# A change to a kernel

A Trainium2 kernel in raw Bass. Each change is traced through the code before it is run; then its result is given, and at the end why.

## The inputs

From the reference program:

~~~python
kernel_name = 'mk_adaln_d1_jaxref_r4_3e8f2e'
~~~

The reference program's inputs, by name, type and shape:

~~~text
L0_attn_x: float32 [4, 512, 512]
L0_attn_Wxproj: float32 [257, 512]
L0_attn_Winproj: float32 [128, 512]
L0_attn_Woutproj: float32 [512, 128]
L0_attn_conv_w: float32 [512, 1, 4]
L0_attn_conv_b: float32 [512]
L0_attn_A_log: float32 [128]
L0_attn_D: float32 [512]
L0_ffn_w_router: float32 [2, 512]
L0_ffn_w_fc: float32 [2, 2048, 512]
L0_ffn_w_proj: float32 [2, 512, 2048]
L0_c: float32 [4, 512]
L0_wmod: float32 [512, 3072]
~~~

## The kernel

This version passes the check below. Parts that the changes do not touch are left out, as marked.

~~~python
import concourse.bass as bass
from concourse import mybir
import numpy as np
from contextlib import ExitStack
F32 = mybir.dt.float32
F32R = mybir.dt.float32r
I32 = mybir.dt.int32
U32 = mybir.dt.uint32
ALU = mybir.AluOpType
ACT = mybir.ActivationFunctionType
P = 128
NB = 4
L = 512
DM = 512
S = 128
TAPS = 4
PAD = TAPS - 1
HID = 2048
NE = 2
TOK = NB * L
KT = DM // P
TJ = L // P
TILE = 256
SUB = TILE // P
NT = TOK // TILE + 1
ROWS = NT * TILE
HB = 256
NHB = HID // HB
HM = HB // P
CH = 8
ROW = DM + 8
XRING = 3
FIRST = 2
RING = 4
MODW = 3 * DM + 8
EPS = 1e-5
NO_TOKEN = 2 * TOK - 1
class Steps:
    def __init__(self, eng, sem):
        self.eng, self.sem, self.n = eng, sem, 0
    def mark(self, ins):
        ins.then_inc(self.sem, 1)
        self.n += 1
        return self.n
    def settle(self):
        self.eng.wait_ge(self.sem, self.n)
    def link(self, ins):
        self.mark(ins)
        self.settle()
def wait(eng, sem, count):
    if isinstance(count, int) and count <= 0:
        return
    eng.wait_ge(sem, count)
def build(nc, x, cT, wmod, wx, win, wout, conv_w, conv_b, A_log, Dvec, w_router, wffn, out):
    with ExitStack() as ctx:
        base = (nc.sbuf_base + 63) // 64 * 64
        def at(name, shape, dt, offset):
            return nc.alloc_sbuf_tensor_at(name, shape, dt, offset=base + offset)
        def sem(name):
            return ctx.enter_context(nc.semaphore(name))
        def psum(name):
            return ctx.enter_context(nc.psum_tensor(name, [P, 512], F32))
        CHB = CH * 512 * 4
# ... lines 64 to 66 left out
        XSB = KT * ROWS * 4
        o_acc = o_xs + 2 * XSB
        AB = HM * TILE * 4
# ... lines 70 to 89 left out
        def take(name, shape, dt=F32):
            o = cur[0]
            cur[0] += (int(np.prod(shape[1:])) * 4 + 31) // 32 * 32
            assert cur[0] <= o_const, cur[0] - o_const
            return at(name, shape, dt, o)
        x_in = take("x_in", [P, XRING, TJ, DM])
        u = take("u", [P, L])
# ... lines 97 to 101 left out
        Bu = take("Bu", [P, L])
        hs = take("hs", [P, L])
        hT = take("hT", [P, KT, L + PAD])
        o_xc = cur[0]
        xc = take("xc", [P, 2, KT, L])
        diag = take("diag", [P, NB, KT, P])
        woutg = take("woutg", [P, NB, DM])
        o_bc = cur[0]
        assert o_bc + (NB - 1) * MODW * 4 >= o_acc + FIRST * SUB * DM * 4
        bc = take("bc", [P, NB, MODW])
        wx_sb = take("wx_sb", [P, KT, 2 * S + 1])
# ... lines 113 to 124 left out
        def const(name, shape, dt=F32):
            o = cur[0]
            cur[0] += (int(np.prod(shape[1:])) * 4 + 31) // 32 * 32
            assert cur[0] <= top, cur[0] - top
            return at(name, shape, dt, o)
        ident = const("ident", [P, P])
        before = const("before", [P, P])
# ... lines 132 to 182 left out
        bank = [psum(f"bank{i}") for i in range(8)]
        pT = bank[0:2]
        pB, pC, pD, pX = bank[2:6]
        pR = bank[6:8]
        hP = bank[0:2]
        yP = bank[2:4]
        xP = bank[4:6]
        ga_dram = nc.dram_tensor("ga_rows", [NB, DM], F32, kind="Internal").ap()
        gb_dram = nc.dram_tensor("gb_rows", [NB, DM], F32, kind="Internal").ap()
        mod_dram = nc.dram_tensor("mod_rows", [NB, MODW], F32, kind="Internal").ap()
        rows_dram = nc.dram_tensor("sorted_tokens", [ROWS, DM], F32, kind="Internal").ap()
        res_dram = nc.dram_tensor("sorted_residuals", [ROWS, ROW], F32, kind="Internal").ap()
# ... lines 195 to 217 left out
        s_mm = sem("mod_row_done")
        s_mr = sem("mod_row_ready")
        s_g5 = sem("gb_row_copied")
        s_wdb = sem("delta_weights_ready")
        s_Dga = sem("D_ga_ready")
        s_diag = sem("diagonals_ready")
        s_wd = sem("router_difference_ready")
        s_wg = sem("out_weights_ready")
# ... lines 226 to 234 left out
        s_zT = sem("zT_done")
        s_hT = sem("hT_ready")
        s_y0 = sem("last_tap_ready")
        s_cv = sem("conv_done")
# ... lines 239 to 244 left out
        s_lw = sem("log_ready")
        s_dl = sem("delta_ready")
        s_dA = sem("decay_ready")
        s_bu = sem("Bu_ready")
        s_hm = sem("state_ready")
        s_y = sem("mixer_output_done")
        s_x2 = sem("x2_ready")
        s_ve2 = sem("expert_stats_ready")
        s_l2 = sem("expert_ln_step")
# ... lines 254 to 265 left out
        s_pf = sem("prefix_counts_done")
        s_rk = sem("ranks_ready")
        s_pos = sem("positions_ready")
        s_tid = sem("token_numbers_ready")
        s_n0 = sem("count_ready")
        s_first = sem("early_count_ready")
        s_dve = sem("dve_steps")
        s_xt = sem("sorted_transposed")
        s_xhi = sem("sorted_hi_ready")
        s_xlo = sem("sorted_lo_ready")
        s_whi = sem("weights_hi_ready")
        s_wlo = sem("weights_lo_ready")
        s_h = [sem(f"h_done{m}") for m in range(HM)]
        s_relu = [sem(f"relu_ready{m}") for m in range(HM)]
        s_q = [sem(f"twice_h_ready{m}") for m in range(HM)]
        s_ah = [sem(f"a_hi_ready{m}") for m in range(HM)]
        s_af = [sem(f"a_full_ready{m}") for m in range(HM)]
        s_al2 = [sem(f"a_lo_ready{m}") for m in range(HM)]
        s_yy = [sem(f"y_done{s}") for s in range(SUB)]
        s_au = [sem("a_used0"), s_yy[SUB - 1]]
        s_yu = [sem(f"y_used{s}") for s in range(SUB)]
        s_fin = sem("final_steps")
        s_or = [sem(f"out_row_ready{s}") for s in range(SUB)]
        EARLY = {1: (0, 1, 2), 2: (3, 4, 5), 3: (6, 7)}
        DVE_H2 = (2, 3)
        def h2_by_pool(b):
            return [j for j in range(TJ) if not (b == NB - 1 and j in DVE_H2)]
        def z2_by_act(b):
            return [j for j in range(TJ) if not (b == NB - 1 and j in DVE_H2)]
        def next_rows(t):
            return (t, t + 1) if t == FIRST else (t + 1,) if FIRST < t < NT - 1 else ()
        def split_after(t):
            return range(FIRST) if t == FIRST else (t - 1,) if t > FIRST else ()
        def out_bank(b, j):
            return pT[j % 2] if b == NB - 1 and j >= 2 else pR[j % 2]
        block = ctx.enter_context(nc.Block())
        @block.sync
        def _(sp):
            def load_wmod(n, row):
                sp.dma_start(wm[n][:, :, :], wmod[row]).then_inc(s_wm[n], 16)
            def load_x(b):
                wait(sp, s_x2, TJ * (b - XRING + 1))
                sp.dma_start(x_in[:, b % XRING], x[b]).then_inc(s_x[b], 16)
            def load_rows(tiles):
                for t in tiles:
                    sp.dma_start(sorted_rows[:, SUB * t:SUB * t + SUB],
                                 rows_dram[TILE * t:TILE * t + TILE].rearrange("(s p) d -> p s d", p=P)).then_inc(s_xs[t], 16)
            sp.dma_start(c_sb[:, :], cT).then_inc(s_c, 16)
            load_wmod(0, 1)
            load_x(0)
            load_wmod(1, 0)
            for dst, src in ((cw[:, :, :], conv_w), (cb[:, :], conv_b), (Dv[:, :], Dvec), (Al[:, :], A_log)):
                sp.dma_start(dst, src).then_inc(s_small, 16)
            load_wmod(2, 2)
            for dst, src in ((wx_sb[:, :, :], wx), (win_sb[:, :, :], win), (wout_sb[:, :], wout)):
                sp.dma_start(dst, src).then_inc(s_wt, 16)
            load_x(1)
            load_wmod(3, 4)
            sp.dma_start(wr[:, :, :].rearrange("p e d -> p (e d)"),
                         w_router.rearrange("e d -> (e d)").partition_broadcast(P)).then_inc(s_wr, 16)
            load_x(2)
            load_wmod(4, 3)
            load_wmod(5, 5)
            sp.wait_ge(s_mr, 3)
            sp.dma_start(ga_dram, modrow[:, 2, :]).then_inc(s_md, 16)
            sp.wait_ge(s_md, 16)
            for b in range(NB):
                sp.dma_start(ga_bc[:, b, :], ga_dram[b].partition_broadcast(P)).then_inc(s_gbc, 16)
            load_x(3)
            sp.wait_ge(s_mr, 5)
            sp.dma_start(mod_dram, packed[:, :]).then_inc(s_md, 16)
            sp.wait_ge(s_md, 32)
            for b in range(NB):
                sp.dma_start(bc[:, b, :], mod_dram[b].partition_broadcast(P)).then_inc(s_bc[b], 16)
            sp.wait_ge(s_mr, 6)
            sp.dma_start(gb_dram, modrow[:, 3, :]).then_inc(s_md, 16)
            sp.wait_ge(s_md, 48)
            for i in range(2):
                sp.dma_start(raw[:, 4 * i:4 * i + 4], wffn[0][:, 4 * i:4 * i + 4]).then_inc(s_raw[i], 16)
            sp.wait_ge(s_x2, TJ * NB)
            sp.wait_ge(s_first, 1)
            early_rows = sp.value_load(firstI[0:1, 0:1], min_val=0, max_val=(NB - 1) * L)
            with sp.If(early_rows > FIRST * TILE - 1):
                sp.wait_ge(s_sc1, 16 * (NB - 1) * TJ)
            with sp.Else():
                sp.wait_ge(s_sc1, 16 * (NB * TJ + SUB))
            load_rows(range(FIRST))
            for i in range(2):
                sp.wait_ge(s_whi, 4 * i + 4)
                sp.wait_ge(s_wlo, 4 * i + 4)
                sp.dma_start(raw[:, 4 * i:4 * i + 4], wffn[1, :, 4 * i:4 * i + 4]).then_inc(s_raw[i], 16)
            sp.wait_ge(s_sc1, 16 * (NB * TJ + SUB))
            load_rows(range(FIRST, NT))
            with sp.Fori(2, NHB) as hb:
                for i in range(2):
# ... lines 361 to 372 left out
        def _(pool):
# ... lines 374 to 388 left out
            for b in range(NB):
                pool.tensor_tensor(woutg[:, b, :], wout_sb[:, :], ga_bc[:, b, :], ALU.mult).then_inc(s_wg, 1)
            pool.memset(res[:, :, :, DM:ROW], 0.0).then_inc(s_pad, 1)
            pool.wait_ge(s_pad, 1)
            def low(hb, c):
                pool.wait_ge(s_whi, CH * hb + c + 1)
                pool.tensor_tensor(Wlo[:, hb % 2, c, :], raw[:, c, :], Whi[:, hb % 2, c, :].bitcast(F32),
                                   ALU.subtract).then_inc(s_wlo, 1)
            for b in range(NB):
# ... lines 398 to 409 left out
                for j in range(TJ):
                    if b == NB - 1 and j in DVE_H2:
                        pool.wait_ge(s_h2d, DVE_H2.index(j) + 1)
                    pool.indirect_dma_start(out=rows_dram, out_offset=bass.IndirectOffsetOnAxis(ap=posI[:, j:j + 1], axis=0),
# ... lines 414 to 431 left out
            def gather_gb(t):
                for s in range(SUB):
                    pool.wait_ge(s_rr[t % RING][s], 16 * (t // RING + 1))
                    wait(pool, s_or[s], t - RING + 1)
                    pool.indirect_dma_start(out=gb_row[t % RING][s][:, :], out_offset=None, in_=gb_dram,
                                            in_offset=bass.IndirectOffsetOnAxis(
                                                ap=res_row[t % RING][s][:, DM + 2:DM + 3].bitcast(I32), axis=0)).then_inc(s_gr[t % RING][s], 16)
# ... lines 439 to 441 left out
            for t in range(NT):
                for s in range(SUB):
                    pool.wait_ge(s_or[s], t + 1)
                    pool.indirect_dma_start(out=out, out_offset=bass.IndirectOffsetOnAxis(
                                                ap=res_row[t % RING][s][:, DM + 1:DM + 2].bitcast(I32), axis=0),
                                            in_=acc[:, SUB * t + s, :], in_offset=None, bounds_check=TOK - 1,
                                            oob_is_err=False).then_inc(s_out[t % RING][s], 16)
                if t + RING - 1 < NT:
                    gather_gb(t + RING - 1)
# ... lines 451 to 454 left out
        def _(act):
            def stats1(b):
                act.wait_ge(s_x[b], 16)
                wait(act, s_rs, b)
                act.wait_ge(s_zT, KT * b)
                for j in range(TJ):
                    act.activation(z[:, j, :], x_in[:, b % XRING, j, :], ACT.Identity, scale=-1.0 / DM,
                                   accum_out=nmean[:, j:j + 1]).then_inc(s_nmean, 1)
                for j in range(TJ):
                    act.wait_ge(s_nmean, TJ * (b - 2) + j + 1)
                    act.activation(z[:, j, :], x_in[:, b % XRING, j, :], ACT.Square, bias=nmean[:, j:j + 1],
                                   accum_out=sumsq[:, j:j + 1]).then_inc(s_sumsq, 1)
            def guess1(b):
                if b < 2:
                    act.wait_ge(s_zz, b + 1)
                    act.activation(lnv[:, :], ve[:, :], ACT.Ln).then_inc(s_l0, 1)
                else:
                    act.wait_ge(s_sumsq, TJ * (b - 1))
                    act.activation(lnv[:, :], sumsq[:, :], ACT.Ln, bias=eps_col[:, 0:1], scale=1.0 / DM).then_inc(s_l0, 1)
                act.wait_ge(s_l0, b + 1)
                act.activation(r0[:, :], lnv[:, :], ACT.Exp, scale=-0.5).then_inc(s_r0, 1)
            def normalize1(b):
                act.wait_ge(s_rs, b + 1)
                wait(act, s_zT, KT * b)
                for j in range(TJ):
                    act.activation(z[:, j, :], x_in[:, b % XRING, j, :], ACT.Identity, bias=nm[:, j:j + 1],
                                   scale=rs[:, j:j + 1]).then_inc(s_z, 1)
            def modulate1(b):
                wait(act, s_cv, KT * b)
                wait(act, s_pb, 2 * b)
                for k in range(KT):
                    act.wait_ge(s_zT, KT * b + k + 1)
                    act.activation(hT[:, k, PAD:PAD + L], pT[k % 2][:, :], ACT.Identity,
                                   bias=cols[:, 0, k, b:b + 1], scale=cols[:, 1, k, b:b + 1]).then_inc(s_hT, 1)
                if b >= 2:
                    margin_exp(b - 2)
                wait(act, s_y, TJ * (b - 1))
                for k in range(KT):
                    act.wait_ge(s_hT, KT * b + k + 1)
                    act.activation(xc[:, b % 2, k, :], hT[:, k, PAD:PAD + L], ACT.Identity,
                                   bias=cb[:, k:k + 1], scale=cw[:, k, PAD:TAPS]).then_inc(s_y0, 1)
            def exp_minus_abs(b):
                act.wait_ge(s_pd, b + 1)
                wait(act, s_dl, b)
                act.activation(u[:, :], pD[:, :], ACT.Abs).then_inc(s_ab, 1)
                act.wait_ge(s_ab, b + 1)
                act.activation(u[:, :], u[:, :], ACT.Exp, scale=-1.0).then_inc(s_u, 1)
            def log_part(b):
                act.wait_ge(s_w1, b + 1)
                act.activation(lw[:, :], w1[:, :], ACT.Ln).then_inc(s_lw, 1)
            def decay(b):
                act.wait_ge(s_dl, b + 1)
                wait(act, s_hm, b)
                act.activation(dA[:, :], delta[:, :], ACT.Exp, scale=Acol[:, 0:1]).then_inc(s_dA, 1)
            def guess2(b):
                act.wait_ge(s_ve2, b + 1)
                act.activation(lnv2[:, :], ve2[:, :], ACT.Ln).then_inc(s_l2, 1)
                act.wait_ge(s_l2, b + 1)
                act.activation(r02[:, :], lnv2[:, :], ACT.Exp, scale=-0.5).then_inc(s_r2, 1)
            def normalize2(b):
                act.wait_ge(s_rs2, b + 1)
                wait(act, s_sc1, 16 * TJ * b)
                for j in z2_by_act(b):
                    act.activation(h2[:, j, :], res[:, b % 2, j, 0:DM], ACT.Identity, bias=nm2[:, j:j + 1],
                                   scale=rs2[:, j:j + 1]).then_inc(s_z2, 1)
            def margin_exp(b):
                act.wait_ge(s_al, b + 1)
                act.activation(eal[:, :], al[:, :], ACT.Exp, scale=-1.0).then_inc(s_ea, 1)
            def diagonals(b):
                for k in range(KT):
                    act.activation(diag[:, b, k, :], ident[:, :], ACT.Identity, scale=Dga[:, k, b:b + 1]).then_inc(s_diag, 1)
            def split(hb, c):
                act.activation(Whi[:, hb % 2, c, :], raw[:, c, :], ACT.Copy).then_inc(s_whi, 1)
# ... lines 528 to 547 left out
            for b in range(NB):
                if b + 2 < NB:
                    stats1(b + 2)
                    guess1(b + 2)
                if b + 1 < NB:
                    diagonals(b + 1)
                for c in EARLY.get(b, ()):
                    act.wait_ge(s_raw[c // 4], 16)
                    split(0, c)
                if b + 1 < NB:
                    exp_minus_abs(b + 1)
                    log_part(b + 1)
                if b + 2 < NB:
                    normalize1(b + 2)
                if b + 1 < NB:
                    decay(b + 1)
                guess2(b)
                if b == 0:
                    act.wait_ge(s_wg, NB)
                normalize2(b)
                if b + 2 < NB:
                    modulate1(b + 2)
                else:
                    margin_exp(b)
            def high_rows(t):
                for s in range(SUB * t, SUB * t + SUB):
                    act.wait_ge(s_xt, s + 1)
                    act.activation(XShi[:, :, P * s:P * s + P], xP[s % 2][:, :].rearrange("p (k t) -> p k t", k=KT),
                                   ACT.Copy).then_inc(s_xhi, 1)
            def job(hb, t):
                i = NT * hb + t
                for m in range(HM):
                    act.wait_ge(s_h[m], i + 1)
                    wait(act, s_q[m], i)
                    act.activation(relu_h[:, m, :], hP[m][:, 0:TILE], ACT.Relu).then_inc(s_relu[m], 1)
                for m in range(HM):
                    act.wait_ge(s_q[m], i + 1)
                    wait(act, s_au[m], i)
                    act.activation(ahi[:, m, :], twice_h[:, m, :], ACT.Square, scale=0.5).then_inc(s_ah[m], 1)
                    wait(act, s_al2[m], i)
                    act.activation(a_full[:, m, :], twice_h[:, m, :], ACT.Square, scale=0.5).then_inc(s_af[m], 1)
            for t in range(FIRST):
                high_rows(t)
            for t in range(NT):
                for n in next_rows(t):
                    high_rows(n)
                job(0, t)
                if t == FIRST:
                    act.wait_ge(s_sc2, 16 * (NB * TJ + SUB))
                for c in split_after(t):
                    act.wait_ge(s_raw[c // 4], 32)
                    split(1, c)
            with act.Fori(1, NHB - 1) as hb:
                job(hb, 0)
                act.wait_ge(s_yy[SUB - 1], NT * hb)
                for i in range(2):
                    with act.Fori(4 * i, 4 * i + 4) as c:
                        job(hb, c + 1)
                        act.wait_ge(s_raw[i], 16 * (hb + 2))
                        split(hb + 1, c)
            with act.Fori(0, NT) as t:
                job(NHB - 1, t)
        @block.tensor
        def _(pe):
            def mod_row(r):
                wait(pe, s_mr, r - 1)
                if r >= 4:
                    pe.wait_ge(s_x2, r - 1)
                pe.wait_ge(s_wm[r], 16)
                for k in range(KT):
                    mm = pe.matmul(pR[r % 2][0:NB, :], sc[:, NB * k:NB * k + NB], wm[r][:, k, :],
                                   start=(k == 0), stop=(k == KT - 1))
                mm.then_inc(s_mm, 1)
            def mod_columns(rows):
                for n in rows:
                    for k in range(KT):
                        o = NB * (KT * n + k)
                        mm = pe.transpose(pX[:, o:o + NB], modrow[0:NB, n, P * k:P * k + P], ident[0:NB, 0:NB])
                mm.then_inc(s_mc, 1)
            def transposes1(b, ks=range(KT)):
                for k in ks:
                    wait(pe, s_hT, KT * b + k - 1)
                    for j in range(TJ):
                        if k == 0:
                            pe.wait_ge(s_z, TJ * b + j + 1)
                        mm = pe.transpose(pT[k % 2][:, P * j:P * j + P], z[:, j, P * k:P * k + P], ident[:, :])
                    mm.then_inc(s_zT, 1)
            def delta_product(b):
                wait(pe, s_dl, b)
                for k in range(KT):
                    pe.wait_ge(s_hT, KT * b + k + 1)
                    mm = pe.matmul(pD[:, :], wdb[:, k, :], hT[:, k, PAD:PAD + L], start=(k == 0), stop=(k == KT - 1))
                mm.then_inc(s_pd, 1)
            def B_C_products(b):
                wait(pe, s_hm, b)
                for n, bk in enumerate((pB, pC)):
                    for k in range(KT):
                        mm = pe.matmul(bk[:, :], wx_sb[:, k, S * n:S * n + S], hT[:, k, PAD:PAD + L],
                                       start=(k == 0), stop=(k == KT - 1))
                    mm.then_inc(s_pb, 1)
            def state_product(b):
                for k in range(KT):
                    pe.wait_ge(s_cv, KT * b + k + 1)
                    mm = pe.matmul(pX[:, :], win_sb[:, k, :], xc[:, b % 2, k, :], start=(k == 0), stop=(k == KT - 1))
                mm.then_inc(s_px, 1)
            def mixer_output(b):
                if b == 0:
                    pe.wait_ge(s_mr, 4)
                pe.wait_ge(s_hm, b + 1)
                pe.wait_ge(s_wg, b + 1)
                pe.wait_ge(s_diag, KT * (b + 1))
                for j in range(TJ):
                    if j < 2:
                        wait(pe, s_rk, b)
                    elif b < NB - 1:
                        pe.wait_ge(s_x2, TJ * b + j - 1)
                    else:
                        pe.wait_ge(s_hT, KT * NB)
                    bank_j = out_bank(b, j)
                    tokens = slice(P * j, P * j + P)
                    pe.matmul(bank_j[:, :], hs[:, tokens], woutg[:, b, :], start=True, stop=False)
                    for m in range(KT):
                        mm = pe.matmul(bank_j[:, P * m:P * m + P], xc[:, b % 2, m, tokens], diag[:, b, m, :],
                                       start=False, stop=(m == KT - 1))
                    mm.then_inc(s_y, 1)
            def prefix(b):
                if b == 0:
                    pe.wait_ge(s_g5, 1)
                pe.wait_ge(s_m1, b + 1)
                pe.wait_ge(s_x2, TJ * (b + 1))
                pe.matmul(pR[0][:, 0:TJ], before[:, :], m1[:, :], start=True, stop=True).then_inc(s_pf, 1)
                pe.matmul(pR[1][:, 0:TJ], ones[:, :], m1[:, :], start=True, stop=True).then_inc(s_pf, 1)
            pe.wait_ge(s_silu, 1)
            mod_row(0)
            mod_row(1)
            pe.wait_ge(s_const, 8)
            pe.wait_ge(s_mr, 2)
            mod_columns((0, 1))
            mod_row(2)
            transposes1(0)
            pe.wait_ge(s_wdb, 1)
            delta_product(0)
            B_C_products(0)
            pe.wait_ge(s_mr, 3)
            pe.wait_ge(s_cols, 1)
            mod_columns((2,))
            mod_row(3)
            pe.wait_ge(s_cols, 2)
            state_product(0)
            transposes1(1)
            for b in range(NB):
                mixer_output(b)
                if b + 1 < NB:
                    delta_product(b + 1)
                if b == 0:
                    mod_row(4)
                    mod_row(5)
                if b + 1 < NB:
                    B_C_products(b + 1)
                    state_product(b + 1)
                if b + 2 < NB:
                    transposes1(b + 2, (0, 1))
                prefix(b)
                if b + 2 < NB:
                    transposes1(b + 2, (2, 3))
            def transpose_rows(t):
                for s in range(SUB * t, SUB * t + SUB):
                    pe.wait_ge(s_xs[t], 16)
                    wait(pe, s_xhi, s - 1)
                    wait(pe, s_xlo, s - 1)
                    for k in range(KT):
                        mm = pe.transpose(xP[s % 2][:, P * k:P * k + P], sorted_rows[:, s, P * k:P * k + P], ident[:, :])
                    mm.then_inc(s_xt, 1)
            PARTS = ((0, 0), (0, 1), (1, 0))
            W, XS, A = (Whi, Wlo), (XShi, XSlo), (ahi, alo)
            def fc(par, hb, t):
                i = NT * hb + t
                def body(e):
                    for m in range(HM):
                        n = 0
                        for k in range(KT):
                            for wp, xp in PARTS:
                                o = HB * (k % 2) + P * m
                                mm = pe.matmul(hP[m][:, 0:TILE], W[wp][:, par, 2 * e + k // 2, o:o + P],
                                               XS[xp][:, k, bass.ds(t * TILE, TILE)],
                                               start=(n == 0), stop=(n == 3 * KT - 1))
                                n += 1
                        mm.then_inc(s_h[m], 1)
                for m in range(HM):
                    wait(pe, s_q[m], i)
                with pe.If(n0 > t * TILE):
                    body(0)
                with pe.Else():
                    body(1)
            def proj(par, hb, t):
                i = NT * hb + t
                def body(e, subs):
                    for m in range(HM):
                        for s in range(SUB):
                            if s not in subs:
                                if m == HM - 1:
                                    pe.matmul(yP[s][:, :], ahi[:, m, P * s:P * s + P], Whi[:, par, 4 + 2 * e + m, :],
                                              start=True, stop=True).then_inc(s_yy[s], 1)
                                continue
                            for n, (ap, wp) in enumerate(PARTS):
                                mm = pe.matmul(yP[s][:, :], A[ap][:, m, P * s:P * s + P], W[wp][:, par, 4 + 2 * e + m, :],
                                               start=(m == 0 and n == 0), stop=(m == HM - 1 and n == 2))
                            if m == HM - 1:
                                mm.then_inc(s_yy[s], 1)
                        if m < HM - 1:
                            mm.then_inc(s_au[m], 1)
                for m in range(HM):
                    pe.wait_ge(s_al2[m], i + 1)
                for s in range(SUB):
                    wait(pe, s_yu[s], i)
                with pe.If(n0 > t * TILE):
                    with pe.If(n0 > t * TILE + P):
                        body(0, (0, 1))
                    with pe.Else():
                        body(0, (0,))
                with pe.Else():
                    with pe.If(n0 > t * TILE - P):
                        body(1, (1,))
                    with pe.Else():
                        body(1, (0, 1))
            def fc_weights_ready(hb):
                pe.wait_ge(s_whi, CH * hb + CH // 2)
                pe.wait_ge(s_wlo, CH * hb + CH // 2)
            def proj_weights_ready(hb):
                pe.wait_ge(s_whi, CH * (hb + 1))
                pe.wait_ge(s_wlo, CH * (hb + 1))
            def rest_of_block(par, hb, last=False):
                fc(par, hb, 1)
                proj_weights_ready(hb)
                proj(par, hb, 0)
                with pe.Fori(2, NT) as t:
                    fc(par, hb, t)
                    proj(par, hb, t - 1)
                if not last:
                    fc_weights_ready(hb + 1)
                    fc(1 - par, hb + 1, 0)
                proj(par, hb, NT - 1)
            pe.wait_ge(s_rk, NB)
            for t in range(FIRST):
                transpose_rows(t)
            pe.wait_ge(s_n0, 2)
            n0 = pe.value_load(n0I[0:1, 0:1], min_val=0, max_val=TOK)
            fc_weights_ready(0)
            proj_weights_ready(0)
            for t in range(NT):
                if t == FIRST:
                    proj(0, 0, t - 1)
                for n in next_rows(t):
                    transpose_rows(n)
                pe.wait_ge(s_xhi, SUB * (t + 1))
                pe.wait_ge(s_xlo, SUB * (t + 1))
                fc(0, 0, t)
                if t > 0 and t != FIRST:
                    proj(0, 0, t - 1)
            fc_weights_ready(1)
            fc(1, 1, 0)
            proj(0, 0, NT - 1)
            with pe.Fori(0, NHB // 2 - 1) as pair:
                rest_of_block(1, 2 * pair + 1)
                rest_of_block(0, 2 * pair + 2)
            rest_of_block(1, NHB - 1, last=True)
        @block.vector
        def _(dve):
            own = Steps(dve, s_dve)
            z2_done = {}
            def stats(rows, stt, mvt, vet, done):
                if rows is not None:
                    for j in range(TJ):
                        own.mark(dve.bn_stats(stt[:, j, :], rows(j)))
                own.settle()
                dve.sem_inc(s_pass, 1)
                for j in range(TJ):
                    own.mark(dve.bn_aggr(mvt[:, j, :], stt[:, j, :]))
                own.settle()
                dve.tensor_scalar(vet[:, :], mvt[:, :, 1], EPS, None, ALU.add).then_inc(done, 1)
            def newton1_steps(b):
                def first():
                    dve.wait_ge(s_r0, b + 1)
                    wait(dve, s_z, TJ * b)
                    own.mark(dve.tensor_tensor(tt[:, :], r0[:, :], r0[:, :], ALU.mult))
                    dve.wait_ge(s_sumsq, TJ * (b - 1))
                    own.link(dve.tensor_scalar(ve[:, :], sumsq[:, :], 1.0 / DM, EPS, ALU.mult, ALU.add))
                def second():
                    own.mark(dve.tensor_tensor(tt[:, :], tt[:, :], ve[:, :], ALU.mult))
                def third():
                    own.settle()
                    own.mark(dve.tensor_scalar(tt[:, :], tt[:, :], -0.5, 1.5, ALU.mult, ALU.add))
                def fourth():
                    own.settle()
                    own.link(dve.tensor_tensor(rs[:, :], r0[:, :], tt[:, :], ALU.mult))
                    dve.tensor_tensor(nm[:, :], nmean[:, :], rs[:, :], ALU.mult).then_inc(s_rs, 1)
                return first, second, third, fourth
            def newton(vet, guess, tmp, rst, mvt, nmt, ready):
                own.link(dve.tensor_tensor(tmp[:, :], guess[:, :], guess[:, :], ALU.mult))
                own.link(dve.tensor_tensor(tmp[:, :], tmp[:, :], vet[:, :], ALU.mult))
                own.link(dve.tensor_scalar(tmp[:, :], tmp[:, :], -0.5, 1.5, ALU.mult, ALU.add))
                own.link(dve.tensor_tensor(rst[:, :], guess[:, :], tmp[:, :], ALU.mult))
                dve.scalar_tensor_tensor(nmt[:, :], mvt[:, :, 0], -1.0, rst[:, :], ALU.mult, ALU.mult).then_inc(ready, 1)
            def stats1(b):
                dve.wait_ge(s_x[b], 16)
                wait(dve, s_rs, b)
                stats(lambda j: x_in[:, b % XRING, j, :], st, mv, ve, s_zz)
            def newton1(b):
                dve.wait_ge(s_r0, b + 1)
                dve.wait_ge(s_zz, b + 1)
                wait(dve, s_z, TJ * b)
                newton(ve, r0, tt, rs, mv, nm, s_rs)
            def conv(b, tap, ks, done):
                for k in ks:
                    if tap == 0:
                        dve.wait_ge(s_y0, KT * b + k + 1)
                    else:
                        dve.wait_ge(s_dve, done[k])
                    ins = dve.scalar_tensor_tensor(xc[:, b % 2, k, :], hT[:, k, tap:tap + L],
                                                   cw[:, k, tap:tap + 1], xc[:, b % 2, k, :], ALU.mult, ALU.add)
                    if tap < PAD - 1:
                        done[k] = own.mark(ins)
                    else:
                        ins.then_inc(s_cv, 1)
            def softplus_residue(b):
                dve.wait_ge(s_u, b + 1)
                wait(dve, s_lw, b)
                dve.tensor_scalar(w1[:, :], u[:, :], 1.0, None, ALU.add).then_inc(s_w1, 1)
                dve.wait_ge(s_w1, b + 1)
                own.link(dve.scalar_tensor_tensor(u[:, :], w1[:, :], -1.0, u[:, :], ALU.add, ALU.subtract))
            def softplus(b):
                dve.wait_ge(s_lw, b + 1)
                own.link(dve.tensor_tensor(lw[:, :], lw[:, :], u[:, :], ALU.subtract))
                wait(dve, s_dA, b)
                dve.scalar_tensor_tensor(delta[:, :], pD[:, :], 0.0, lw[:, :], ALU.max, ALU.add).then_inc(s_dl, 1)
            def scan(b):
                p = b - 1
                dve.wait_ge(s_dl, b + 1)
                dve.wait_ge(s_pb, 2 * b + 1)
                own.mark(dve.tensor_tensor(Bu[:, :], delta[:, :], pB[:, :], ALU.mult))
# ... lines 888 to 895 left out
                dve.wait_ge(s_dA, b + 1)
                wait(dve, s_y, TJ * b)
                own.mark(dve.tensor_tensor_scan(hs[:, :], dA[:, :], Bu[:, :], 0.0, ALU.mult, ALU.add))
                if p >= 0:
                    ranks(p)
                own.settle()
                dve.wait_ge(s_pb, 2 * b + 2)
                dve.tensor_tensor(hs[:, :], hs[:, :], pC[:, :], ALU.mult).then_inc(s_hm, 1)
                if p >= 0:
                    positions(p)
                    top_weight(p)
            def residual(b, j):
                dve.wait_ge(s_y, TJ * b + j + 1)
                dve.tensor_tensor(res[:, b % 2, j, 0:DM], out_bank(b, j)[:, :], x_in[:, b % XRING, j, :], ALU.add).then_inc(s_x2, 1)
            def stats2(b):
                dve.wait_ge(s_x2, TJ * (b + 1))
                wait(dve, s_rs2, b)
                rows = lambda j: res[:, b % 2, j, 0:DM]
                if b == NB - 1:
                    own.mark(dve.bn_stats(st2[:, TJ - 1, :], rows(TJ - 1)))
                    rows = None
                stats(rows, st2, mv2, ve2, s_ve2)
            def newton2(b):
                dve.wait_ge(s_r2, b + 1)
                dve.wait_ge(s_ve2, b + 1)
                wait(dve, s_z2, TJ * b)
                newton(ve2, r02, tt2, rs2, mv2, nm2, s_rs2)
            def margins(b):
                dve.wait_ge(s_bc[b], 16)
                for j in range(TJ):
                    if j in z2_by_act(b):
                        dve.wait_ge(s_z2, TJ * b + j + 1)
                    else:
                        dve.wait_ge(s_dve, z2_done[j])
                    dve.tensor_tensor_reduce(junk[:, :], h2[:, j, :], bc[:, b, 2 * DM:3 * DM], 1.0, 0.0, ALU.mult, ALU.add,
# ... lines 931 to 935 left out
            def row_candidates(b):
                dve.wait_ge(s_m1, b + 1)
                own.link(dve.tensor_tensor(pos[:, :], m1[:, :], back[:, TJ * b:TJ * b + TJ], ALU.mult))
                own.mark(dve.tensor_tensor(pos[:, :], pos[:, :], tokF[:, TJ * b:TJ * b + TJ], ALU.add))
            def counts(b):
                dve.wait_ge(s_pf, 2 * b + 2)
                own.mark(dve.tensor_tensor_scan(incl[:, :], ones[:, 0:TJ], pR[1][:, 0:TJ], run[:, 0:1], ALU.mult, ALU.add))
            def ranks(b):
                own.settle()
                own.mark(dve.tensor_copy(run[:, :], incl[:, TJ - 1:TJ]))
                own.link(dve.tensor_tensor(rank[:, :], incl[:, :], pR[1][:, 0:TJ], ALU.subtract))
                dve.tensor_tensor(rank[:, :], rank[:, :], pR[0][:, 0:TJ], ALU.add).then_inc(s_rk, 1)
                if b == NB - 2:
                    own.link(dve.tensor_scalar(firstf[:, :], run[:, :], -1.0, float((NB - 1) * L), ALU.mult, ALU.add))
                    dve.tensor_copy(firstI[:, :], firstf[:, :]).then_inc(s_first, 1)
            def positions(b):
                dve.wait_ge(s_rk, b + 1)
                wait(dve, s_sc1, 16 * TJ * b)
                wait(dve, s_sc2, 16 * TJ * b)
                dve.tensor_tensor(posI[:, :], pos[:, :], rank[:, :], ALU.subtract).then_inc(s_pos, 1)
            def top_weight(b):
                dve.wait_ge(s_ea, b + 1)
                own.link(dve.tensor_scalar(den[:, :], eal[:, :], 1.0, None, ALU.add))
                dve.wait_ge(s_pad, 1)
                dve.reciprocal(res[:, b % 2, :, DM:DM + 1], den[:, :].rearrange("p (j o) -> p j o", o=1)).then_inc(s_tw, 1)
            def clamp(g, sg, ab, signal):
                own.link(dve.tensor_scalar(sg, g, 0.0, 2.0, ALU.is_ge, ALU.mult))
                own.link(dve.scalar_tensor_tensor(ab, g, -1.0, g, ALU.mult, ALU.max))
                own.link(dve.tensor_scalar(ab, ab, 0.25, None, ALU.max))
                dve.scalar_tensor_tensor(g, sg, -1.0, ab, ALU.add, ALU.mult).then_inc(signal, 1)
            def mod_row(r, dst, one):
                dve.wait_ge(s_mm, r + 1)
                return dve.tensor_scalar(dst, pR[r % 2][0:NB, :], one, None, ALU.add)
            def clamp_row(n):
                clamp(modrow[0:NB, n, :], junk[0:NB, :], modrow[0:NB, 0, :], s_mr)
            def columns(lo, hi, n):
                dve.wait_ge(s_mc, n)
                return dve.tensor_copy(cols[:, lo:hi, :, :].rearrange("p n k b -> p (n k b)"),
                                       pX[:, KT * NB * lo:KT * NB * hi])
            own.mark(dve.memset(ones[:, :], 1.0))
# ... lines 976 to 984 left out
            newton1(0)
            mod_row(0, modrow[0:NB, 1, :], 1.0).then_inc(s_mr, 1)
            mod_row(1, modrow[0:NB, 0, :], 0.0).then_inc(s_mr, 1)
            dve.wait_ge(s_wt, 48)
            for k in range(KT):
                ins = dve.tensor_scalar(wdb[:, k, :], ones[:, :], wx_sb[:, k, 2 * S:2 * S + 1], None, ALU.mult)
                if k < KT - 1:
                    own.mark(ins)
                else:
                    ins.then_inc(s_wdb, 1)
            columns(0, 2, 1).then_inc(s_cols, 1)
# ... lines 996 to 1014 left out
            for b in range(NB):
                nxt = b + 1 < NB
                scan(b)
                if b == 0:
                    own.link(mod_row(3, packed[0:NB, 0:DM], 1.0))
                    dve.tensor_tensor(packed[0:NB, 2 * DM:3 * DM], packed[0:NB, 0:DM], wdiff[0:NB, :], ALU.mult).then_inc(s_mr, 1)
                wait(dve, s_sc2, 16 * TJ * (b - 1))
                taps = {}
                newton_steps = newton1_steps(b + 2) if b + 2 < NB else None
                between = [lambda: conv(b + 1, 0, (0, 1), taps), lambda: conv(b + 1, 0, (2, 3), taps),
                           lambda: conv(b + 1, 1, (0, 1), taps), lambda: conv(b + 1, 1, (2, 3), taps)]
                for j in range(TJ):
                    if nxt:
                        between[j]()
                    residual(b, j)
                    if b + 2 < NB and j == 3:
                        newton_steps[0]()
                    if b == NB - 1 and j < TJ - 1:
                        dve.wait_ge(s_x2, TJ * b + j + 1)
                        own.mark(dve.bn_stats(st2[:, j, :], res[:, b % 2, j, 0:DM]))
                if nxt:
                    for k in range(KT):
                        if k == 2:
                            softplus_residue(b + 1)
                        conv(b + 1, 2, (k,), taps)
                        if newton_steps and k < 3:
                            newton_steps[k + 1]()
                    softplus(b + 1)
                if b == 0:
                    own.link(mod_row(4, packed[0:NB, DM:2 * DM], 0.0))
                    dve.tensor_tensor_reduce(junk[0:NB, :], packed[0:NB, DM:2 * DM], wdiff[0:NB, :], 1.0, 0.0, ALU.mult,
                                             ALU.add, packed[0:NB, 3 * DM:3 * DM + 1]).then_inc(s_mr, 1)
                    dve.wait_ge(s_mr, 5)
                stats2(b)
                newton2(b)
# ... lines 1050 to 1074 left out
                if b == 0:
                    dve.wait_ge(s_g5, 1)
                    clamp_row(3)
            def low_rows(t):
                for s in range(SUB * t, SUB * t + SUB):
                    dve.wait_ge(s_xhi, s + 1)
                    dve.tensor_tensor(XSlo[:, :, P * s:P * s + P], xP[s % 2][:, :].rearrange("p (k t) -> p k t", k=KT),
                                      XShi[:, :, P * s:P * s + P].bitcast(F32), ALU.subtract).then_inc(s_xlo, 1)
            def twice(hb, t):
                i = NT * hb + t
                for m in range(HM):
                    dve.wait_ge(s_relu[m], i + 1)
                    wait(dve, s_af[m], i)
                    dve.tensor_tensor(twice_h[:, m, :], relu_h[:, m, :], hP[m][:, 0:TILE], ALU.add).then_inc(s_q[m], 1)
            def low(hb, t):
                i = NT * hb + t
                for m in range(HM):
                    dve.wait_ge(s_af[m], i + 1)
                    wait(dve, s_au[m], i)
                    dve.tensor_tensor(alo[:, m, :], a_full[:, m, :], ahi[:, m, :].bitcast(F32),
                                      ALU.subtract).then_inc(s_al2[m], 1)
            def accumulate(mode, hb, t):
                i = NT * hb + t
                for s in range(SUB):
                    dve.wait_ge(s_yy[s], i + 1)
                    sub = acc[:, bass.ds(SUB * t + s, 1), :].rearrange("p o d -> p (o d)")
                    if mode == "first":
                        dve.tensor_copy(sub, yP[s][:, :]).then_inc(s_yu[s], 1)
                    else:
                        dve.tensor_tensor(sub, sub, yP[s][:, :], ALU.add).then_inc(s_yu[s], 1)
            def finish_rows(t):
                for s in range(SUB):
                    sub, row = acc[:, SUB * t + s, :], res_row[t % RING][s]
                    dve.wait_ge(s_yu[s], NT * (NHB - 1) + t + 1)
                    dve.wait_ge(s_rr[t % RING][s], 16 * (t // RING + 1))
                    dve.wait_ge(s_gr[t % RING][s], 16 * (t // RING + 1))
                    dve.scalar_tensor_tensor(sub, sub, row[:, DM:DM + 1], gb_row[t % RING][s][:, :], ALU.mult,
                                             ALU.mult).then_inc(s_fin, 1)
                for s in range(SUB):
                    sub, row = acc[:, SUB * t + s, :], res_row[t % RING][s]
                    dve.wait_ge(s_fin, SUB * t + s + 1)
                    dve.tensor_tensor(sub, sub, row[:, 0:DM], ALU.add).then_inc(s_or[s], 1)
            def finish_block(mode, hb):
                twice(hb, 0)
                accumulate(mode, hb - 1, NT - 1)
                low(hb, 0)
            for t in range(FIRST):
                low_rows(t)
            for t in range(NT):
                if t == FIRST:
                    accumulate("first", 0, t - 1)
                for n in next_rows(t):
                    low_rows(n)
                twice(0, t)
                if t > 0 and t != FIRST:
                    accumulate("first", 0, t - 1)
                low(0, t)
            finish_block("first", 1)
            with dve.Fori(1, NHB - 1) as hb:
                with dve.Fori(1, NT) as t:
                    twice(hb, t)
                    accumulate("add", hb, t - 1)
                    low(hb, t)
                finish_block("add", hb + 1)
            for t in range(1, NT):
                twice(NHB - 1, t)
                accumulate("add", NHB - 1, t - 1)
                low(NHB - 1, t)
                finish_rows(t - 1)
            accumulate("add", NHB - 1, NT - 1)
            finish_rows(NT - 1)
def kernel(**inputs):
    import concourse.bacc as bacc
    from concourse.bass_utils import run_bass_kernel_spmd as run_spmd
    a = {k.removeprefix("L0_"): np.asarray(v) for k, v in inputs.items()}
    def rows(m):
        return m.reshape(m.shape[0] // P, P, -1).transpose(1, 0, 2)
    fc = a["ffn_w_fc"].reshape(NE, NHB, HB, KT, P).transpose(1, 4, 0, 3, 2).reshape(NHB, P, CH // 2, 512)
    proj = a["ffn_w_proj"].reshape(NE, DM, NHB, HM, P).transpose(2, 4, 0, 3, 1).reshape(NHB, P, CH // 2, 512)
    arrays = {
        "x": a["attn_x"].reshape(NB, TJ, P, DM).transpose(0, 2, 1, 3),
        "cT": rows(a["c"].T).reshape(P, KT * NB),
# ... lines 1157 to 1167 left out
    arrays = {k: np.ascontiguousarray(v) for k, v in arrays.items()}
    nc = bacc.Bacc("TRN2", target_bir_lowering=False, num_devices=1)
    args = [nc.dram_tensor(k, v.shape, mybir.dt.from_np(v.dtype), kind="ExternalInput").ap() for k, v in arrays.items()]
    out = nc.dram_tensor("out", (TOK, DM), F32, kind="ExternalOutput").ap()
    build(nc, *args, out)
    r = run_spmd(nc, [arrays], core_ids=[0])
    return r.results[0]["out"].reshape(NB, L, DM)
~~~

## The check

Each version is built for the chip and then run in the instruction-level simulator with its race detector on. The run must end, and the outputs must be finite and agree with the reference within bounds. A version can fail by a data race, a semaphore race, a deadlock, NaN or inf, wrong values, a read of memory that it has not written, or a refusal by the build. The simulator fills memory that was never written with NaN and refuses most reads of bytes that still belong to an earlier tile.

## Change 1, to the kernel above

~~~diff
--- before.py
+++ after.py
@@ -293,11 +293,11 @@
         def z2_by_act(b):
             return [j for j in range(TJ) if not (b == NB - 1 and j in DVE_H2)]
         def next_rows(t):
-            return (t, t + 1) if t == FIRST else (t + 1,) if FIRST < t < NT - 1 else ()
+            return (t + 1,) if t == FIRST else (t + 1,) if FIRST < t < NT - 1 else ()
         def split_after(t):
             return range(FIRST) if t == FIRST else (t - 1,) if t > FIRST else ()
         def out_bank(b, j):
-            return pT[j % 2] if b == NB - 1 and j >= 2 else pR[j % 2]
+            return (pD, pT[0], pT[1], pR[0])[j] if b == NB - 1 else (pD, pR[0], pR[1], pR[0])[j]
         block = ctx.enter_context(nc.Block())
         @block.sync
         def _(sp):
@@ -574,12 +574,14 @@
                     act.wait_ge(s_xt, s + 1)
                     act.activation(XShi[:, :, P * s:P * s + P], xP[s % 2][:, :].rearrange("p (k t) -> p k t", k=KT),
                                    ACT.Copy).then_inc(s_xhi, 1)
-            def job(hb, t):
+            def job(hb, t, between=()):
                 i = NT * hb + t
                 for m in range(HM):
                     act.wait_ge(s_h[m], i + 1)
                     wait(act, s_q[m], i)
                     act.activation(relu_h[:, m, :], hP[m][:, 0:TILE], ACT.Relu).then_inc(s_relu[m], 1)
+                for n in between:
+                    high_rows(n)
                 for m in range(HM):
                     act.wait_ge(s_q[m], i + 1)
                     wait(act, s_au[m], i)
@@ -591,7 +593,7 @@
             for t in range(NT):
                 for n in next_rows(t):
                     high_rows(n)
-                job(0, t)
+                job(0, t, (FIRST,) if t == FIRST - 1 else ())
                 if t == FIRST:
                     act.wait_ge(s_sc2, 16 * (NB * TJ + SUB))
                 for c in split_after(t):
@@ -650,26 +652,37 @@
                     pe.wait_ge(s_cv, KT * b + k + 1)
                     mm = pe.matmul(pX[:, :], win_sb[:, k, :], xc[:, b % 2, k, :], start=(k == 0), stop=(k == KT - 1))
                 mm.then_inc(s_px, 1)
+            def skip_product(b, j):
+                out_j = out_bank(b, j)
+                if out_j is pD:
+                    pe.wait_ge(s_dl, b + 1)
+                elif out_j in pT:
+                    pe.wait_ge(s_hT, KT * NB)
+                elif b < NB - 1 and j == TJ - 1:
+                    pe.wait_ge(s_x2, TJ * b + 2)
+                else:
+                    wait(pe, s_rk, b)
+                    if b == 0:
+                        pe.wait_ge(s_mr, 4)
+                pe.wait_ge(s_diag, KT * (b + 1))
+                for m in range(KT):
+                    pe.matmul(out_j[:, P * m:P * m + P], xc[:, b % 2, m, P * j:P * j + P], diag[:, b, m, :],
+                              start=(m == 0), stop=False)
+            def state_output(b, j):
+                pe.matmul(out_bank(b, j)[:, :], hs[:, P * j:P * j + P], woutg[:, b, :], start=False, stop=True).then_inc(s_y, 1)
+            def early_skips(b):
+                return (0, 1, 2) if b == NB - 1 else (0,)
             def mixer_output(b):
-                if b == 0:
-                    pe.wait_ge(s_mr, 4)
+                late = [j for j in range(TJ) if j not in early_skips(b)]
+                own_bank = late if b == NB - 1 else late[:-1]
+                for j in own_bank:
+                    skip_product(b, j)
                 pe.wait_ge(s_hm, b + 1)
                 pe.wait_ge(s_wg, b + 1)
-                pe.wait_ge(s_diag, KT * (b + 1))
                 for j in range(TJ):
-                    if j < 2:
-                        wait(pe, s_rk, b)
-                    elif b < NB - 1:
-                        pe.wait_ge(s_x2, TJ * b + j - 1)
-                    else:
-                        pe.wait_ge(s_hT, KT * NB)
-                    bank_j = out_bank(b, j)
-                    tokens = slice(P * j, P * j + P)
-                    pe.matmul(bank_j[:, :], hs[:, tokens], woutg[:, b, :], start=True, stop=False)
-                    for m in range(KT):
-                        mm = pe.matmul(bank_j[:, P * m:P * m + P], xc[:, b % 2, m, tokens], diag[:, b, m, :],
-                                       start=False, stop=(m == KT - 1))
-                    mm.then_inc(s_y, 1)
+                    if j in late and j not in own_bank:
+                        skip_product(b, j)
+                    state_output(b, j)
             def prefix(b):
                 if b == 0:
                     pe.wait_ge(s_g5, 1)
@@ -695,9 +708,11 @@
             pe.wait_ge(s_cols, 2)
             state_product(0)
             transposes1(1)
+            skip_product(0, 0)
             for b in range(NB):
                 mixer_output(b)
                 if b + 1 < NB:
+                    pe.wait_ge(s_x2, TJ * b + 1)
                     delta_product(b + 1)
                 if b == 0:
                     mod_row(4)
@@ -707,6 +722,9 @@
                     state_product(b + 1)
                 if b + 2 < NB:
                     transposes1(b + 2, (0, 1))
+                if b + 1 < NB:
+                    for j in early_skips(b + 1):
+                        skip_product(b + 1, j)
                 prefix(b)
                 if b + 2 < NB:
                     transposes1(b + 2, (2, 3))
@@ -795,13 +813,15 @@
             fc_weights_ready(0)
             proj_weights_ready(0)
             for t in range(NT):
+                for n in next_rows(t):
+                    transpose_rows(n)
                 if t == FIRST:
                     proj(0, 0, t - 1)
-                for n in next_rows(t):
-                    transpose_rows(n)
                 pe.wait_ge(s_xhi, SUB * (t + 1))
                 pe.wait_ge(s_xlo, SUB * (t + 1))
                 fc(0, 0, t)
+                if t == FIRST - 1:
+                    transpose_rows(FIRST)
                 if t > 0 and t != FIRST:
                     proj(0, 0, t - 1)
             fc_weights_ready(1)
@@ -1121,11 +1141,13 @@
             for t in range(FIRST):
                 low_rows(t)
             for t in range(NT):
+                for n in next_rows(t):
+                    low_rows(n)
                 if t == FIRST:
                     accumulate("first", 0, t - 1)
-                for n in next_rows(t):
-                    low_rows(n)
                 twice(0, t)
+                if t == FIRST - 1:
+                    low_rows(FIRST)
                 if t > 0 and t != FIRST:
                     accumulate("first", 0, t - 1)
                 low(0, t)
~~~

### Trace

1. The diff, in order.
 - `next_rows(FIRST)` gives (3,) instead of (2, 3).
 - `out_bank`: batches 0 to 2 use (pD, pR[0], pR[1], pR[0]); batch 3 uses (pD, pT[0], pT[1], pR[0]).
 - Scalar `job` gains `between`, with rows of tile 2 handled inside job(0, 1).
 - PE: `mixer_output` is split into `skip_product` and `state_output`. Waits on s_rk, s_x2, s_hT, s_mr and s_diag move, and a wait on s_dl is added.
 - PE: `skip_product(0, 0)` is added before the loop, a wait `s_x2 >= TJ*b+1` before `delta_product(b+1)`, and early skips before `prefix(b)`.
 - PE expert loop: `transpose_rows(FIRST)` goes after fc(0,0,1), and the `next_rows` transposes go before proj at t=2.
 - Vector expert loop: `low_rows` is moved to match.

2. Does the moved tile 2 deadlock? PE at t=1 runs fc(0,0,1), then transposes s=4 (needs s_xhi and s_xlo 3) and s=5 (needs 4), all reached by tiles 0 and 1. Scalar does relu(0,1), then high_rows(2), which waits s_xt 5 and 6, and then squares. Vector does twice(0,1), low_rows(2) on s_xhi 5 and 6, accumulate(0), low(0,1). PE then runs proj(0,0,0) on s_al2 1, set at t=0. s_au for the squares of job 1 comes from that proj, and nothing PE needs for it lies behind high_rows(2). The load of tile 2 depends only on s_sc1 and the block 0 weights. No cycle.

3. The trip t=2: PE transposes s=6 (counts 5) and s=7 (counts 6), then proj(0,0,1) needs s_al2 2 and s_yu 1, both given by Vector at t=1. Vector does low_rows(3), accumulate(1), twice(2). Scalar does high_rows(3), job(0,2). For fc(0,0,2), s_xhi 6 is met. At t=7 rows of tile 8 are handled, and at t=8 none. All nine tiles are covered once.

4. Are the written bits right in the reversed accumulation? `start=(m == 0)` clears the bits of the whole 2 KiB bank over all four quadrants, since the output has 128 partitions. Pieces m=1..3 then overwrite columns whose bits are clear, and `state_output` with `start=False` adds over 512 columns whose bits are all set. The Trainium skill's PSUM page gives exactly that zero region. Open groups lie in separate banks (pD, pR[0], pR[1]; in batch 3 pD, pT[0], pT[1], pR[0]), so none clears another. Values are sound.

5. pD as an output bank. `skip_product(0, 0)` waits s_dl 1. That increment is on the read of pD by `softplus`, and the Abs read precedes it through s_u. xc comes through s_cv 4 in `state_product(0)`, and diag through s_diag 4. The next writer, `delta_product(1)`, waits s_x2 1, which is residual(0, 0) having read pD. In batch 3, xP[0] is the same bank; the PE reaches it after s_rk 4, which follows prefix(3) and s_x2 16. Ordered.

6. pR inside batch 0. `skip_product(0, 1)` writes pR[0] after s_mr 4, and `skip_product(0, 2)` writes pR[1]. s_mr 4 follows scan(0) on Vector, which needs nothing from the mixer, so it does not block. j=3 writes pR[0] again after `pe.wait_ge(s_x2, TJ * b + 2)`, i.e. 2, so residual(0, 1) has read it. Good within the mixer.

7. Who writes pR after the mixer of batch 0? `mod_row(4)` and `mod_row(5)`, whose waits are unchanged:
 `if r >= 4: pe.wait_ge(s_x2, r - 1)` and the output `pR[r % 2][0:NB, :]`.
 For r=4 the wait is s_x2 3 and the bank is pR[0]. For r=5 it is s_x2 4 and pR[1]. In the old map, j=2 sat in pR[0] and j=3 in pR[1], so 3 and 4 were exact. In the new map j=3 sits in pR[0], read by residual(0, 3), which makes s_x2 4.
 Question: does anything else put residual(0, 3) before mod_row(4)? PE waits between state_output(0, 3) and mod_row(4) are s_x2 1, s_dl 1, s_hT 5 to 8, s_mr 3, s_x2 3 and s_wm[4] 16. s_hT 8 is from modulate1(1), whose results feed conv(1, 0), which Vector runs before residual(0, 1). s_mr 3 precedes mod_row(3). The last is a load. None implies s_x2 4.

8. Following Vector: after residual(0, 2) raises s_x2 to 3, it runs `between[3]`, that is conv(1, 1, (2, 3)), two instructions of 512 columns, and only then residual(0, 3), which reads all 128 partitions of pR[0]. PE is released at 3 and its first matmul with `start=True` writes partitions 0 to 3 of pR[0], all 512 columns. Write and read overlap in bytes with no order; it is also the same bank and quadrant from two engines. On the likely schedule rows 0 to 3 of the fourth residual would even be replaced by modulation sums. A race detector sees the pair whichever comes first.

9. Remaining places. prefix(b) waits s_x2 4*(b+1), so it covers j=3 in pR[0]. For b=1, skips into pR wait s_rk 1; ranks(0) follows prefix(0), which waited s_g5. Early skips for batch 1 wait s_dl 2, which Vector gives without prefix(0). Early skips for batch 3 into pT wait s_hT 16, the last reads of pT. xc reuse is covered, since modulate1(2) waits s_y 4, raised by matmuls after all the skips of batch 0. No deadlock found. The left-out lines add no PE wait to mod_row, whose body is printed whole.

10. Weighing: the expert reordering, the bits and pD all close. The one fault is mod_row(4) against residual(0, 3) on pR[0], unordered on every schedule and early in the run. Wrong values would be its consequence, but the race is met first. The forecast is a data race.

Verdict before the run: it fails with a data race (chance of passing: 4 in 100).

### Result

The version failed with a data race.

~~~text
PsumBankConflict: PSUM bank conflict (core 0): DVE READ(bank6) and the earlier PE WRITE(bank6) both use PSUM bank 6, partitions 0-31, and nothing orders them: the earlier instruction is PE instruction #104 and engine DVE is only synchronized with PE instructions through #96.
Prior Instruction I-1512 :  PE Matmult out=[dt.float32@bank6_set:[[512, 4], [1, 512]]] in=[dt.float32@wm4_102_set+1536:[[2048, 128], [1, 512]], dt.float32@sc_114_set+12:[[16, 128], [1, 4]]] start_tensor_calc=False stop_tensor_calc=True tile_size=(128, 32) tile_position=(0, 0)  update:S[mod_row_done]++1
Current Instruction I-4306 : DVE TensorTensor wait:S[mixer_output_done]>=4 out=[dt.float32@res_77_set+1560:[[4160, 128], [1, 512]]] in=[dt.float32@bank6_set:[[512, 128], [1, 512]], dt.float32@x_in_80_set+1536:[[6144, 128], [1, 512]]] op=AluOpType.add  update:S[x2_ready]++1
~~~

## Trying a fix

Steps 7 and 8 found it: I-1512 is the `k=3` matmul of `mod_row(4)`, I-4306 is `residual(0, 3)`, and bank6 is `pR[0]`. The repair must hold `mod_row(4)` until `s_x2` reaches 4; `mod_row(5)` already waits for 4.

~~~diff
--- before.py
+++ after.py
@@ -615,5 +615,5 @@
                 wait(pe, s_mr, r - 1)
                 if r >= 4:
-                    pe.wait_ge(s_x2, r - 1)
+                    pe.wait_ge(s_x2, TJ)
                 pe.wait_ge(s_wm[r], 16)
                 for k in range(KT):
~~~

Count 4 is raised by `residual(0, 3)` itself, so its read of `pR[0]` precedes the first matmul of `mod_row(4)`. That residual needs `s_y` 4 and convolution steps whose PE inputs come earlier, so no cycle arises. The other bank reuses carry matching counts. The risk is a second fault that the early stop hid, in batches 1 to 3 or the expert loop, where left-out lines and aliased storage matter. Chance of passing: 87 in 100.

The patched version passed the check.

The pass confirms that waiting for `TJ`, which is 4, closes the pair, and the run met no second fault; the patched version was not run on a chip. The patch cures the fault. Row 4 now starts only after the last residual of batch 0 has read the bank they share; row 5 waits for 4 as before. All of change 1 stays, and the printed code shows no other place to mend.

## Why change 1 failed

Engines that share a PSUM bank and quadrant must be ordered, whichever bytes they touch: the message reports that conflict, and the Trainium skill's PSUM page gives the rule. In the passing kernel j=2 used `pR[0]` and j=3 used `pR[1]`, so `r - 1` was the exact count for both rows. On a chip the pair could collide, or partitions 0 to 3 of the mixer output could be overwritten before they are read (not run).

The trace in hindsight. Steps 7 and 8 decided it, by setting the unchanged wait against the new bank of j=3 and listing the PE waits in between. The message bears out step 8's likely order, with the PE write first. The pass of the patched version, which keeps the expert reordering, the reversed accumulation and the use of `pD`, agrees with steps 2 to 6 and 9 in the simulator. The deciding finding rested on no left-out lines; some side checks, such as who raises `s_g5` and where `softplus(0)` runs, touch them.

To carry over. When a change moves an output to another PSUM bank, find every other use of that bank in the same quadrants, including in functions the diff does not touch, and check that it is ordered against the accesses that another engine makes to the moved output. Where a semaphore count gives that order, recount it against the access that now comes last.
